# A change to a kernel

A Trainium2 kernel in raw Bass. Each change is traced through the code before it is run; then its result is given, and at the end why.

## The inputs

From the reference program:

~~~python
kernel_name = 'mk_xattn_ffn_d1_seqx_r4_aa7a8a'
~~~

The reference program's inputs, by name, type and shape:

~~~text
x: float32 [4, 512, 512]
ctx_2048: float32 [4, 512, 512]
L0_xattn_ln_w: float32 [512]
L0_xattn_ln_b: float32 [512]
L0_xattn_wq: float32 [2048, 512]
L0_xattn_wq_scale: float32 []
L0_xattn_q_in_scale: float32 [512]
L0_xattn_wqx: float32 [2048, 512]
L0_xattn_wqx_scale: float32 []
L0_xattn_qx_in_scale: float32 [512]
L0_xattn_wk: float32 [1024, 512]
L0_xattn_wk_scale: float32 []
L0_xattn_k_in_scale: float32 [512]
L0_xattn_wv: float32 [1024, 512]
L0_xattn_wv_scale: float32 []
L0_xattn_v_in_scale: float32 [512]
L0_xattn_w_kv_x: float32 [2048, 512]
L0_xattn_qln_w: float32 [128]
L0_xattn_qln_b: float32 [128]
L0_xattn_kln_w: float32 [128]
L0_xattn_kln_b: float32 [128]
L0_xattn_qxln_w: float32 [128]
L0_xattn_qxln_b: float32 [128]
L0_xattn_kxln_w: float32 [128]
L0_xattn_kxln_b: float32 [128]
L0_xattn_wproj: float32 [512, 4096]
L0_xattn_proj_w_scale: float32 []
L0_xattn_proj_in_scale: float32 []
L0_xattn_proj_smooth: float32 [4096]
L0_ffn_wq_gate: int32 [1408, 512]
L0_ffn_s_gate: float32 [1408]
L0_ffn_wq_up: int32 [1408, 512]
L0_ffn_s_up: float32 [1408]
L0_ffn_wq_down: int32 [512, 1408]
L0_ffn_s_down: float32 [512]
~~~

## The kernel

This version passes the check below. Parts that the changes do not touch are left out, as marked.

~~~python
import itertools
from contextlib import ExitStack
import numpy as np
import concourse.bass as bass
from concourse import mybir
F32 = mybir.dt.float32
BF16 = mybir.dt.bfloat16
I16 = mybir.dt.int16
I32 = mybir.dt.int32
ALU = mybir.AluOpType
ACT = mybir.ActivationFunctionType
AX_X = mybir.AxisListType.X
P = 128
B, T, DM = 4, 512, 512
NTOK = B * T
G, D = 8, 128
HPG = 2
NH = G * HPG
CH = DM // P
TT = T // P
HID = 1408
HC = HID // P
SETS = 4
GW = 8 * D
WP_HALF = 2 * NH // 2
HEADS = 2 * HPG
UNITS = HEADS * TT
TILES = 2 * TT
# ... lines 29 to 36 left out
PT_BUFS = 4
FREE = 1
# ... lines 39 to 42 left out
for _name, _n in (("ln_w", CH), ("ln_b", CH), ("in_scale", SETS * CH), ("w_scale", SETS), ("qln_w", 1), ("qln_b", 1),
                  ("qxln_w", 1), ("qxln_b", 1), ("kln_w", 1), ("kln_b", 1), ("kxln_w", 1), ("kxln_b", 1),
                  ("s_gate", HC), ("s_up", HC), ("proj_in", 1), ("proj_w", 1), ("smooth", G * HEADS)):
    COLS[_name] = (sum(n for _, n in COLS.values()), _n)
NCOLS = sum(n for _, n in COLS.values())
def block_kernel(nc, x, ctx_t, w_group, w_proj, w_ffn, cols, s_down, out):
    x_tiles = x.rearrange("(b t p) d -> b p t d", b=B, p=P)
    out_tiles = out.rearrange("(b t p) d -> b t p d", b=B, p=P)
    ctx_chunks = ctx_t.rearrange("(c p) t -> p c t", p=P)
# ... lines 52 to 58 stand in the diff
            return stack.enter_context(nc.sbuf_tensor(name, shape, dt))
        def psum(name):
            return stack.enter_context(nc.psum_tensor(name, [P, 512], F32))
        def sem(name):
# ... lines 63 to 70 stand in the diff
        w_raw = sb("w_raw", [P, 2 * GW], F32)
        ident = sb("ident", [P, P], F32)
        col = sb("col", [P, NCOLS], F32)
        wscale = sb("wscale", [P, CH * 8], F32)
        qscaled = sb("qscaled", [P, 6], F32)
        pscale = sb("pscale", [P, 1], F32)
        centre = sb("centre", [P, 8], F32)
        minus_half = sb("minus_half", [P, TT], F32)
        stats = sb("stats", [P, TT, 6], F32)
        moments = sb("moments", [P, TT, 2], F32)
        spread = sb("spread", [P, TT], F32)
        neg_mean = sb("neg_mean", [P, TT], F32)
        rstd = sb("rstd", [P, TT], F32)
        shift = sb("shift", [P, TT], F32)
        w_sum = sb("w_sum", [P, 8], F32)
        w_mean = sb("w_mean", [P, 8], F32)
# ... lines 87 to 93 stand in the diff
        class Carve:
            def __init__(self, region):
# ... lines 96 to 107 left out
        def c_(name, i=0, n=1):
            at = COLS[name][0] + i
            return col[:, at:at + n]
# ... lines 111 to 113 left out
        carve = Carve(wide)
# ... lines 115 to 126 left out
        carve = home(0)
# ... lines 128 to 131 left out
        carve = home(2 * RB)
# ... lines 133 to 144 left out
        carve = Carve(local)
        carve.at = 2 * 2 * 2 * 3 * T + 2 * 2 * TT * D
# ... lines 147 to 150 left out
        carve = Carve(local)
        qk_hi = carve([2, 2, 3, T], BF16)
        qk_lo = carve([2, 2, 3, T], BF16)
        v_lo = carve([2, 2, TT, D], BF16)
        pp = carve([PP_BUFS, 2, T], BF16)
        p_exp = carve([2, T], F32)
        y = carve([2, T], BF16)
        carve.at += T
        summed = carve([T], BF16)
# ... lines 160 to 166 stand in the diff
        x1 = carve([2 * TT * DM], F32)
        z3 = carve([TT, DM], F32)
# ... lines 169 to 174 left out
        ps_s = [psum(f"ps_s{i}") for i in range(2)]
# ... lines 176 to 178 left out
        ps_o = [psum(f"ps_o{i}") for i in range(2)]
        ps_zt = [ps_qt, ps_y]
        IN_BANKS = [*ps_o, ps_y]
        ps_up = ps_o
        EARLY_BANKS = [*ps_pj, ps_qt]
        OUT_BANKS = [*EARLY_BANKS, ps_s[1]]
        START_BANKS = [*ps_pj, *ps_s]
        def raw(c):
            return w_raw[:, bass.ds((c % 2) * GW, GW)]
# ... lines 188 to 196 stand in the diff
        const_ready = sem("const_ready")
        scales_ready = sem("scales_ready")
# ... lines 199 to 220 left out
        proj_done = sem("proj_done")
        sq_done = sem("sq_done")
        vhi_done = sem("vhi_done")
        vlo_done = sem("vlo_done")
        red_done = sem("red_done")
# ... lines 226 to 229 left out
        qklo_done = sem("qklo_done")
        s_done = sem("s_done")
# ... lines 232 to 240 stand in the diff
        mag_done = sem("mag_done")
        total_done = sem("total_done")
        clipped = sem("clipped")
        heads_done = sem("heads_done")
        heads_stored = sem("heads_stored")
# ... lines 246 to 279 left out
        GU_AT = G * HEADS * DM
# ... lines 281 to 284 left out
        FFN_CUT = -(-(CH * 2 * HID + HC * DM) // FFN_CASTS)
        SLOTS = B * UNITS
# ... lines 287 to 297 stand in the diff
                      "hi1": (13, 23, 34, 44), "lo": (14, 24, 36, 46)}
        PREP = {"sums": 3, "scale0": 6, "scale1": 7, "scale2": 10, "scale3": 11, "hi0": 14, "hi1": 14, "lo": 15}
        PREP_BASE = (-20, -4, 12, 28)
# ... lines 301 to 308 stand in the diff
        OUT_FIRST = HEADS_FIRST + 2
        NEXT_HEADS, NEXT_CLIP = SLOTS + 3, SLOTS + 7
        SUM_SLOTS = (SLOTS + 6, SLOTS + 6, SLOTS + 8)
# ... lines 312 to 315 left out
        LAST_AT = SLOTS * (G - 1)
        TAIL_AT = [LAST_AT - SLOTS + 52 + 2 * n for n in range(WP_PIECES // 2)]
        TAIL_AT += [LAST_AT + 4 + 19 * n // 10 for n in range(GU_DONE - WP_PIECES // 2)]
        TAIL_AT += [LAST_AT + SLOTS + 6 + n for n in range(WD_PIECES)]
# ... lines 320 to 332 left out
        def unit_at(slot, lag, first):
            u = slot - lag
            return [u] if u < SLOTS and (u >= 0 or not first) else []
        def head_at(slot, lag, first):
            u = slot - lag - (TT - 1)
            return [u // TT] if u % TT == 0 and u < SLOTS and (u >= 0 or not first) else []
# ... lines 339 to 346 left out
        def prep_at(g, slot, step):
            at = SLOTS * g + slot
            found = [CH + c for c in range(CH) if at == FIRST_PREP[step][c]]
            return found + [CH * t + c for t in range(2, G) for c in range(CH)
                            if at == SLOTS * (t - 1) + PREP_BASE[c] + PREP[step]]
        def load_at(n):
            return FIRST_LOADS.get(n, SLOTS * (n // CH - 1) + LOAD_BASE[n % CH])
        def tile_place(k):
            return (k // TILES + 1) % 2, k % TILES
# ... lines 356 to 358 left out
        def at_start(t):
            return isinstance(t, int) and t < TILES
        HEAD_OF_TURN = (2, 0, 1)
# ... lines 362 to 369 stand in the diff
            if n < WP_PIECES:
# ... lines 371 to 378 left out
            end = min(at + GW, HC * DM)
            return packed[:, WD_AT + at:WD_AT + end], wd.rearrange("p c n -> p (c n)")[:, at:end]
        def home_free(n):
            if n < WP_PIECES // 2:
                return GROUP_TILES * (G - 1)
            if n < X_DONE:
                return GROUP_TILES * (G - 1) + TILES
# ... lines 386 to 392 left out
        def _(sp):
            for first in (w_loaded, heads_stored, *out_stored):
                sp.sem_inc(first, 16 * FREE)
# ... lines 396 to 400 left out
            def load_weights(c):
                if c >= 2:
                    sp.wait_ge(w_loaded, 16 * (c - 1 + FREE))
# ... lines 404 to 415 left out
            load_weights(0)
# ... lines 417 to 428 stand in the diff
                load_ctx(b)
            def load_half(n, half):
# ... lines 431 to 433 left out
                at = slice(half * (GW // 2), (half + 1) * (GW // 2))
# ... lines 435 to 438 left out
            def tail_load(n):
                src, dst = tail_piece(n)
# ... lines 441 to 443 left out
                sp.wait_ge(proj_done, home_free(n))
                if n >= 2:
                    sp.wait_ge(tail_in[n % 2], 16 * (n // 2))
                sp.dma_start(dst, src).then_inc(tail_in[n % 2], 16)
            def load_heads(p):
                if p == 0:
                    sp.wait_ge(proj_done, GROUP_TILES * G)
                    sp.wait_ge(heads_stored, 16 * (GROUP_HEADS * (G - 1) + HEADS + FREE))
# ... lines 452 to 456 left out
            def load_next_heads(half):
                if half == 0:
                    sp.wait_ge(heads_stored, 16 * (GROUP_HEADS * (G - 1) + 2 * HEADS + FREE))
# ... lines 460 to 463 left out
            def group(g, first, last):
                for slot in slots(last):
                    for u in unit_at(slot, TURN_LAG, first):
# ... lines 467 to 473 stand in the diff
                    for n, half in itertools.product(range(CH + EARLY_LOADS, CH * G), range(2)):
                        if SLOTS * g + slot == load_at(n) + HALF_STEP * half:
                            load_half(n, half)
                    if SLOTS * g + slot in TAIL_AT:
                        tail_load(TAIL_AT.index(SLOTS * g + slot))
                    if last and HEADS_FIRST <= slot < HEADS_FIRST + HEADS_PIECES:
# ... lines 480 to 503 stand in the diff
            sp.dma_start(sdown[:], s_down).then_inc(sdown_in, 16)
            def store(b, tt):
                sp.wait_ge(out_ready, TT * b + tt + 1)
                dst = out_tiles[b, tt] if isinstance(b, int) else out_tiles[bass.ds(b, 1), tt].rearrange("o p d -> (o p) d")
                sp.dma_start(dst, y_out[:, tt % 2]).then_inc(out_stored[tt % 2], 16)
            sp.wait_ge(heads_stored, 16 * (GROUP_HEADS * G + FREE))
            with sp.Fori(1, B) as b:
                sp.wait_ge(pj_done, TT * b)
                sp.dma_start(heads_in.rearrange("p g h t -> p g (h t)"),
                             heads_dram[bass.ds(b, 1)].rearrange("o g p n -> p (o g) n")).then_inc(heads_back, 16)
                sp.wait_ge(x1_done, TT * b)
                sp.dma_start(x_res[:], x_tiles[bass.ds(b, 1)].rearrange("o p t d -> (o p) t d")).then_inc(x_back, 16)
# ... lines 516 to 519 left out
            for stored in out_stored:
                sp.wait_ge(stored, 16 * (B * TT // 2 + FREE))
        @block.tensor
        def _(pe):
            mm, tr = nc.tensor.matmul, nc.tensor.transpose
# ... lines 525 to 540 left out
            def project(b, i, half, par, t):
                c0 = i % TT
                tok = slice(c0 * P, (c0 + 1) * P)
                dst = tile_bank(i, t)
# ... lines 545 to 549 left out
                cross = i >= TT
# ... lines 551 to 563 left out
                if half == 1:
                    last.then_inc(proj_done, 1)
# ... lines 566 to 570 left out
            def turn_qk(q, j, n, tiles):
# ... lines 572 to 575 left out
                for i in range(TT):
                    last = tr(ps_qt[:, i * P:(i + 1) * P], qn[:, q % 2 * TT + i, h * D:(h + 1) * D], ident[:])
# ... lines 578 to 580 left out
            for i in range(TILES):
# ... lines 582 to 588 left out
            turn_in(B - 1, CH - 1)
            turn_qk(0, 1, 1, TT)
# ... lines 591 to 610 stand in the diff
                        turns = GROUP_TURNS * g + 3 * (2 * b + cross)
                        if qt == 0:
                            pe.wait_ge(qklo_done, turns + 1)
                            pe.wait_ge(full_done, turns + 2 + hh)
                        if not first or u >= 2:
                            pe.wait_ge(exp_done, SLOTS * g + u - 1)
                        qs = slice(qt * P, (qt + 1) * P)
                        q_h, q_l = qk_hi[:, b % 2, cross, hh, qs], qk_lo[:, b % 2, cross, hh, qs]
                        k_h, k_l = qk_hi[:, b % 2, cross, 2], qk_lo[:, b % 2, cross, 2]
                        mm(ps_s[u % 2][:], q_h, k_h, start=True, stop=False)
                        mm(ps_s[u % 2][:], q_h, k_l, start=False, stop=False)
                        if qt == 0:
                            pe.wait_ge(qklo_done, turns + 2 + hh)
                        mm(ps_s[u % 2][:], q_l, k_h, start=False, stop=True).then_inc(s_done, 1)
                    for q, j in turn_at(slot, 0, first, last):
                        turn_qk(q, j, GROUP_TURNS * g + 3 * (2 + q) + j, GROUP_TILES * g + TT * (3 + q))
                    for tt, f in out_list(slot) if last else ():
                        if tt == 0 and f == 0:
                            for landed, count in tail_waits(WP_PIECES):
                                pe.wait_ge(landed, count)
                            pe.wait_ge(qn_done, GROUP_TILES * G)
# ... lines 632 to 635 left out
                        if tt == EARLY_TILES and f == 0:
                            pe.wait_ge(exp_done, SLOTS * G)
# ... lines 638 to 725 left out
        def _(act):
            a = nc.scalar.activation
            def weight_scale(c):
                act.wait_ge(w_step, 2 * (c + 1))
                for h in range(7):
                    head = raw(c)[:, h * D:(h + 1) * D]
# ... lines 732 to 734 left out
            def weight_hi(par, c, count, half=None):
                act.wait_ge(w_scaled, count)
                act.sem_inc(waited_act, 1)
                at, end = (half * GW // 2, (half + 1) * GW // 2) if half is not None else (0, GW)
# ... lines 739 to 758 left out
            def ctx_part(b):
                act.wait_ge(ctx_loaded, 16 * (b + 1))
                a(ctx_hi[b][:], ctx_in(b), ACT.Copy).then_inc(ctx_hi_done, 1)
# ... lines 762 to 779 left out
            def squares(i, t):
                act.wait_ge(proj_done, t + 1)
# ... lines 782 to 788 stand in the diff
                if not isinstance(t, int) or t >= TILES:
                    act.wait_ge(qt_done, turns)
                for h in range(3):
                    hs = slice(h * D, (h + 1) * D)
                    last = a(qn[:, i, hs], tile_bank(i, t)[:, hs], ACT.Copy, scale=head_rstd[:, i % 2, h:h + 1])
                last.then_inc(qn_done, 1)
            def qk_columns(q, j):
                cross = q % 2
                if j == 0:
                    return qscaled[:, 4 + cross:5 + cross], c_("kxln_b") if cross else c_("kln_b")
                return qscaled[:, 2 * cross:2 * cross + 1], qscaled[:, 2 * cross + 1:2 * cross + 2]
            def qk_high(q, j, n):
                act.wait_ge(qt_done, n + 1)
                b, cross = quad_place(q)
                w, bias = qk_columns(q, j)
                a(qk_hi[:, b, cross, HEAD_OF_TURN[j]], ps_qt[:], ACT.Identity, bias=bias, scale=w)
            def qk_whole(q, j, n):
                if not isinstance(n, int) or n >= 2:
                    act.wait_ge(qklo_done, n - 1)
                w, bias = qk_columns(q, j)
                a(qk_full[:, (q + j) % 2], ps_qt[:], ACT.Identity, bias=bias, scale=w).then_inc(full_done, 1)
# ... lines 810 to 848 left out
            act.wait_ge(xq_done, OPENING_PIECES)
            act.wait_ge(ctx_lo_done, CTX_DIRECT)
# ... lines 851 to 860 stand in the diff
                        for n in prep_at(g, slot, f"hi{half}"):
                            if n >= 2 * CH:
# ... lines 863 to 868 left out
                    for u in unit_at(slot, EXP_LAG, first):
# ... lines 870 to 876 stand in the diff
                            .then_inc(exp_done, 1)
                    for k in tile_at(slot, QN_LAG, first, last):
                        head_norm(tile_place(k)[1], GROUP_TILES * g + TILES + k, GROUP_TURNS * g + 3 * (1 + k // TT))
# ... lines 880 to 883 left out
            def finish(b):
                for tt in range(TT):
                    act.wait_ge(z3t_done, TT * b + tt + 1)
                    a(zt_hi[:, :, tt * P:(tt + 1) * P], ps_zt[tt % 2].rearrange("p (c t) -> p c t", c=CH), ACT.Copy)\
                        .then_inc(zthi_done, 1)
                def h_part(m):
                    act.wait_ge(hid_done, HC * b + m + 1)
                    a(h_hi[:, m], hid[:, m % 2], ACT.Copy).then_inc(hhi_done, 1)
                for m in range(HC):
# ... lines 893 to 895 left out
                    a(silu[:, m % 2], ps_pj[m % 2][:], ACT.Silu, scale=c_("s_gate", m)).then_inc(silu_done, 1)
# ... lines 897 to 902 left out
        def _(pool):
# ... lines 904 to 912 left out
            def cast(n):
                if n < WP_CASTS:
                    cols_of = slice(WP_CUT * n, WP_CUT * (n + 1))
                    src, dst = w_proj[:, cols_of], packed[:, cols_of]
                else:
                    at = FFN_CUT * (n - WP_CASTS)
                    end = min(at + FFN_CUT, CH * 2 * HID + HC * DM)
                    src, dst = w_ffn[:, at:end], packed[:, GU_AT + at:GU_AT + end]
                nc.gpsimd.dma_start(dst, src).then_inc(cast_out[n], 16)
            pool.wait_ge(const_ready, 2)
            power(0).then_inc(ln_rstd, 1)
            for b in range(1, B):
# ... lines 925 to 928 left out
                tt_(shift[:], neg_mean[:], rstd[:], ALU.mult).then_inc(ln_rstd, 1)
# ... lines 930 to 935 left out
            def qk_rest(q, j, n):
                pool.wait_ge(full_done, n + 1)
                b, cross = quad_place(q)
# ... lines 939 to 949 left out
            def group(g, first, last):
                for slot in slots(last):
                    for q, j in turn_at(slot, REST_LAG, first, last):
                        qk_rest(q, j, GROUP_TURNS * g + 3 * (2 + q) + j)
                    for u in unit_at(slot, LO_LAG, first):
                        pool.wait_ge(exp_done, SLOTS * g + u + 1)
                        tt_(pp[:, u % PP_BUFS, 1], p_exp[:, u % 2], pp[:, u % PP_BUFS, 0], ALU.subtract)\
                            .then_inc(plo_done, 1)
                    for k in tile_at(slot, VAR_LAG, first, last):
                        head_power(tile_place(k)[1], GROUP_TILES * g + TILES + k)
            for g in range(G):
                group(g, g == 0, g == G - 1)
            with pool.Fori(0, B) as b:
                power(B + b).then_inc(ln_rstd, 1)
                for m in range(HC):
                    pool.wait_ge(hhi_done, HC * b + m + 1)
                    tt_(h_lo[:, m], hid[:, m % 2], h_hi[:, m], ALU.subtract).then_inc(hlo_done, 1)
        @block.vector
# ... lines 968 to 980 stand in the diff
                v.tensor_scalar(qscaled[:, k:k + 1], c_(name), factor, None, ALU.mult)
# ... lines 982 to 984 left out
            v.memset(sq[:, :, D:D + 2], D * EPS)
            v.memset(wscale[:], 1.0).then_inc(ones_set, 1)
            dve.wait_ge(ones_set, 3)
            for s in range(SETS):
                sets = slice(s * CH, (s + 1) * CH)
                v.tensor_tensor(ln_scale[:, sets], c_("ln_w", 0, CH), rscale[:, sets], ALU.mult)
                v.tensor_tensor(ln_bias[:, sets], c_("ln_b", 0, CH), rscale[:, sets], ALU.mult)
            for k, s in ((0, 0), (1, 0), (2, 2), (3, 3), (4, 1), (5, 1)):
                last = v.tensor_scalar(wscale[:].rearrange("p (c k) -> p c k", k=8)[:, :, k], c_("in_scale", s * CH, CH),
                                       c_("w_scale", s), None, ALU.mult)
            last.then_inc(scales_ready, 1)
            dve.wait_ge(scales_ready, 1)
            for c in range(ACT_FIRST, CH):
                v.scalar_tensor_tensor(wcentre[:, 8 * c:8 * c + 8], wscale[:, 8 * c:8 * c + 8], -1.0, centre[:],
                                       ALU.mult, ALU.mult).then_inc(wcentre_set, 1)
            def weight_sums(c, count):
                if count <= 2:
                    if c == 1:
                        dve.wait_ge(w_second, 16)
                    else:
                        dve.wait_ge(w_loaded, 16 * (1 + FREE))
# ... lines 1006 to 1011 left out
                v.tensor_tensor(w_mean[:], w_sum[:], centre[:], ALU.mult).then_inc(w_step, 1)
            def weight_scale(c, piece, count):
                if piece == 0:
                    dve.wait_ge(w_step, 2 * count)
                for k in range(SCALE_CUTS[piece], SCALE_CUTS[piece + 1]):
                    head = raw(c)[:, k * D:(k + 1) * D]
# ... lines 1018 to 1024 left out
            def weight_lo(par, c, count):
# ... lines 1026 to 1028 left out
                v.tensor_tensor(lo, raw(c), hi, ALU.subtract).then_inc(w_ready, 1)
# ... lines 1030 to 1032 left out
            def ln_moments(n):
                dve.wait_ge(ln_step, LN_STEPS * n + TT)
                dve.sem_inc(waited_dve, 1)
# ... lines 1036 to 1040 left out
            def ln_twice_variance(n):
# ... lines 1042 to 1044 left out
                v.tensor_scalar(spread[:], moments[:, :, 1], 1.0 + EPS, EPS * EPS, ALU.mult, ALU.add).then_inc(ln_var, 1)
# ... lines 1046 to 1056 left out
            def quantise(n, b, c, wide_by, between={}):
# ... lines 1058 to 1067 left out
                v.tensor_scalar(magnitude, magnitude, MIN_BINADE, KEEP4, ALU.max, ALU.mult).then_inc(quant_step, 1)
# ... lines 1069 to 1075 left out
                v.tensor_tensor(val, val, magnitude, ALU.subtract).then_inc(xq_done, 1)
            def quantise_late(c, step):
# ... lines 1078 to 1084 left out
                if step == 1:
                    dve.wait_ge(xq_done, n)
                    dve.wait_ge(ctx_lo_done, ctx_pieces(CTX_DIRECT))
                    dve.sem_inc(waited_dve, 1)
                    v.tensor_scalar(magnitude.bitcast(I16), val.bitcast(I16), EXPONENT, None, ALU.bitwise_and)\
                        .then_inc(quant_step, 1)
                if step == 2:
                    v.tensor_scalar(magnitude, magnitude, MIN_BINADE, KEEP4, ALU.max, ALU.mult).then_inc(quant_step, 1)
                if step == 3:
                    v.tensor_tensor(val, val, magnitude, ALU.add).then_inc(quant_step, 1)
                if step == 4:
                    v.tensor_tensor(val, val, magnitude, ALU.subtract).then_inc(xq_done, 1)
# ... lines 1097 to 1108 left out
            def ctx_rest(b):
                dve.wait_ge(ctx_hi_done, b + 1)
                v.tensor_tensor(ctx_lo[b][:], ctx_in(b), ctx_hi[b][:], ALU.subtract).then_inc(ctx_lo_done, 1)
            def ctx_piece(b, c):
                dve.wait_ge(ctx_hi_done, b + 1)
                v.tensor_tensor(ctx_lo[b][:, c], ctx_in(b)[:, c], ctx_hi[b][:, c], ALU.subtract).then_inc(ctx_lo_done, 1)
            def head_squares(i, t):
                dve.wait_ge(sq_done, t + 1)
                v.tensor_reduce(sq_sum[:, i % 2, 0:3], sq[:, :, 0:D + 1], AX_X, ALU.add)\
                    .then_inc(red_done, 1)
# ... lines 1119 to 1125 stand in the diff
            def weight_shifts(c):
                dve.wait_ge(w_loaded, 16 * (c + FREE))
# ... lines 1128 to 1132 left out
                v.tensor_tensor(w_shift[:, 8 * (c % 2):8 * (c % 2) + 8], w_sum[:], wcentre[:, 8 * c:8 * c + 8], ALU.mult)\
# ... lines 1134 to 1180 left out
            def x1_at(b, tt):
# ... lines 1182 to 1184 left out
                return x1[:, bass.ds((b % 2) * (TT * DM) + tt * DM, DM)]
            def first_sum(tt):
# ... lines 1187 to 1190 left out
                v.scalar_tensor_tensor(x1_at(0, tt), OUT_BANKS[tt][:], pscale[:, 0:1], x_res[:, tt], ALU.mult, ALU.add)\
# ... lines 1192 to 1194 left out
            def first_norm():
# ... lines 1196 to 1198 left out
                for tt in range(TT):
                    v.tensor_scalar(z3[:, tt], x1_at(0, tt), moments[:, tt, 0:1], rstd[:, tt:tt + 1],
# ... lines 1201 to 1223 stand in the diff
                    for n, at in enumerate(LATE_SLOTS if first else ()):
                        if slot == at:
# ... lines 1226 to 1236 left out
                        view = early_heads.rearrange("p g h t -> p (g h t)")
                        v.tensor_scalar(view, view, FP8_MAX, -FP8_MAX, ALU.min, ALU.max).then_inc(early_clipped, 1)
# ... lines 1239 to 1245 stand in the diff
                        for n in prep_at(g, slot, f"scale{piece}"):
                            weight_scale(n % CH, piece, n + 1)
# ... lines 1248 to 1251 left out
                        weight_lo(n // CH % 2, n % CH, n + 1)
                    for n in range(X_DONE, GU_DONE):
# ... lines 1254 to 1260 stand in the diff
                        v.tensor_scalar(ps_y[:], ps_y[:, T // 2:T].bitcast(BF16), MIN_BINADE, MAX_BINADE, ALU.max, ALU.min).then_inc(mag_done, 1)
# ... lines 1262 to 1269 stand in the diff
                dve.wait_ge(x_back, 16 * b)
                for tt in range(TT):
                    dve.wait_ge(pj_done, TT * b + tt + 1)
                    v.scalar_tensor_tensor(x1_at(b, tt), banks[tt][:], pscale[:, 0:1], x_res[:, tt], ALU.mult, ALU.add)\
                        .then_inc(x1_done, 1)
                dve.wait_ge(x1_done, TT * (b + 1))
                dve.sem_inc(waited_dve, 1)
                layer_norm(B + b, lambda tt: x1_at(b, tt), z3)
            def output(b, tt):
                dve.wait_ge(down_done, TT * b + tt + 1)
                v.tensor_tensor(scaled[:, tt % 2], ps_s[tt % 2][:], sdown[:], ALU.mult).then_inc(scaled_done, 1)
                dve.wait_ge(scaled_done, TT * b + tt + 1)
                dve.wait_ge(out_stored[tt % 2], 16 * (TT // 2 * b + tt // 2 + FREE))
                v.tensor_tensor(y_out[:, tt % 2], scaled[:, tt % 2], x1_at(b, tt), ALU.add).then_inc(out_ready, 1)
            def z_rest(b, tt):
                dve.wait_ge(zthi_done, TT * b + tt + 1)
                dst = slice(tt * P, (tt + 1) * P)
                v.tensor_tensor(zt_lo[:, :, dst], ps_zt[tt % 2].rearrange("p (c t) -> p c t", c=CH), zt_hi[:, :, dst],
                                ALU.subtract).then_inc(ztlo_done, 1)
            def hidden(b, clip_next):
                for m in range(HC):
# ... lines 1291 to 1294 left out
                    v.scalar_tensor_tensor(hid[:, m % 2], ps_up[m % 2][:], c_("s_up", m), silu[:, m % 2],
                                           ALU.mult, ALU.mult).then_inc(hid_done, 1)
# ... lines 1297 to 1319 left out
            residual(B - 1, ps_s * 2)
# ... lines 1321 to 1324 left out
def kernel(**inputs):
# ... lines 1326 to 1328 left out
    xa = {k[len("L0_xattn_"):]: v for k, v in a.items() if k.startswith("L0_xattn_")}
    ff = {k[len("L0_ffn_"):]: v for k, v in a.items() if k.startswith("L0_ffn_")}
    def per_group(w, n):
        return w.reshape(G, n, DM).transpose(0, 2, 1)
    kvx = xa["w_kv_x"]
    w_group = np.concatenate([per_group(xa["wq"], 256), per_group(xa["wk"], 128), per_group(xa["wv"], 128),
# ... lines 1335 to 1341 stand in the diff
        return w.reshape(-1, P, w.shape[1]).transpose(1, 0, 2)
    def chunked(v):
        return v.reshape(-1, P).T
    parts = {
        "ln_w": chunked(xa["ln_w"]), "ln_b": chunked(xa["ln_b"]),
        "in_scale": np.concatenate([chunked(xa[f"{n}_in_scale"]) for n in ("q", "qx", "k", "v")], axis=1),
        "w_scale": np.concatenate([column(xa[f"w{n}_scale"]) for n in ("q", "qx", "k", "v")], axis=1),
        **{n: chunked(xa[n]) for n in ("qln_w", "qln_b", "qxln_w", "qxln_b", "kln_w", "kln_b", "kxln_w", "kxln_b")},
        "s_gate": chunked(ff["s_gate"]), "s_up": chunked(ff["s_up"]),
        "smooth": smooth, "proj_in": column(xa["proj_in_scale"]), "proj_w": column(xa["proj_w_scale"]),
    }
    arrays = {
        "x": a["x"].reshape(NTOK, DM),
        "ctx_t": a["ctx_2048"].reshape(NTOK, DM).T,
        "w_group": w_group,
        "w_proj": by_partition(w_proj).reshape(P, -1),
        "w_ffn": np.concatenate([by_partition(np.concatenate([ff["wq_gate"].T, ff["wq_up"].T], axis=1)).reshape(P, -1),
# ... lines 1359 to 1369 left out
~~~

## The check

Each version is built for the chip and then run in the instruction-level simulator with its race detector on. The run must end, and the outputs must be finite and agree with the reference within bounds. A version can fail by a data race, a semaphore race, a deadlock, NaN or inf, wrong values, a read of memory that it has not written, or a refusal by the build. The simulator fills memory that was never written with NaN and refuses most reads of bytes that still belong to an earlier tile.

## Change 1, to the kernel above

~~~diff
--- before.py
+++ after.py
@@ -52,7 +52,7 @@
     wg_chunks = w_group.rearrange("g (c p) n -> g c p n", p=P)
     heads_dram = nc.dram_tensor("quantised_heads", (B, G, P, HEADS * T), BF16, kind="Internal").ap()
     packed = nc.dram_tensor("packed_weights", (P, (G * HEADS + HC) * DM + CH * 2 * HID), BF16, kind="Internal").ap()
-    smooth_dram = nc.dram_tensor("inverse_smooth", (G, HEADS * D), F32, kind="Internal").ap()
+    sums_dram = nc.dram_tensor("inverse_sums", (G * B * HEADS, P * TT), F32, kind="Internal").ap()
     stack = ExitStack()
     with stack:
         def sb(name, shape, dt):
@@ -63,8 +63,8 @@
             return stack.enter_context(nc.semaphore(name))
         wide = sb("wide", [P, 65536], BF16)
         local = sb("local", [P, 38720], BF16)
-        v_hi = sb("v_hi", [P, 2, 2, TT, D + 2], BF16)
-        rsmooth = sb("rsmooth", [P, 2 * HEADS * D], F32)
+        v_hi = sb("v_hi", [P, 2, 2, TT, D], BF16)
+        inv_sums = sb("inv_sums", [P, 2, P * TT], F32)
         inv_smooth = sb("inv_smooth", [P, G * HEADS], F32)
         ln_scale = sb("ln_scale", [P, SETS * CH], F32)
         ln_bias = sb("ln_bias", [P, SETS * CH], F32)
@@ -87,7 +87,8 @@
         w_shift = sb("w_shift", [P, 2 * 8], F32)
         wcentre = sb("wcentre", [P, CH * 8], F32)
         neg_max = sb("neg_max", [P, 4], F32)
-        r_sum = sb("r_sum", [P, 4], F32)
+        r_sum = sb("r_sum", [P, 2, TT], F32)
+        r_inv = sb("r_inv", [P, 2, TT], F32)
         sq_sum = sb("sq_sum", [P, 2, 4], F32)
         head_rstd = sb("head_rstd", [P, 2, 4], F32)
         warm = sb("warm", [P, 1], F32)
@@ -160,7 +161,7 @@
         pt = carve([PT_BUFS, 2 * TT, P], BF16)
         qn = carve([TILES, 3 * D], F32)
         heads_n = carve([2, T], BF16)
-        heads_t = carve([HEADS, T], BF16)
+        carve.at += HEADS * T
         sq = carve([3, D + 2], F32)
         qk_full = carve([2, T], F32)
         carve = Carve(local)
@@ -188,9 +189,6 @@
         waited_act = sem("waited_act")
         waited_dve = sem("waited_dve")
         waited_sp = sem("waited_sp")
-        smooth_in = sem("smooth_in")
-        smooth_inverted = sem("smooth_inverted")
-        smooth_out = sem("smooth_out")
         cols_in = sem("cols_in")
         ident_zero = sem("ident_zero")
         ones_set = sem("ones_set")
@@ -232,9 +230,10 @@
         max_done = sem("max_done")
         exp_done = sem("exp_done")
         rsum_done = sem("rsum_done")
+        sums_out = [sem(f"sums_out{i}") for i in range(2)]
+        sums_in = [sem(f"sums_in{i}") for i in range(2)]
         plo_done = sem("plo_done")
         pt_landed = [sem(f"pt_landed{i}") for i in range(PT_BUFS)]
-        turned = [sem(f"turned{i}") for i in range(2)]
         pv_done = sem("pv_done")
         y_done = sem("y_done")
         binade_done = sem("binade_done")
@@ -287,11 +286,12 @@
         GROUP_TILES = B * TILES
         GROUP_HEADS = B * HEADS
         MAX_LAG, EXP_LAG, LO_LAG, TURN_LAG = 1, 1, 1, 3
-        PV_LAG, Y_LAG, HEAD_LAG, STORE_LAG = 5, 6, 10, 12
+        PV_LAG, STORE_LAG = 5, 12
+        SUM_LAG, SUM_OUT_LAG, SUM_IN_LAG = 2, 3, 5
         SQ_LAG, VAR_LAG, QN_LAG = 1, 1, 2
         QT_SLOTS = (10, 12, 14)
         QK_LAG, FULL_LAG, REST_LAG = 0, 1, 3
-        QUANT_LAG, QUANT_END_LAG = 6, 9
+        QUANT_LAG, QUANT_END_LAG = 8, 11
         SCALE_CUTS = (0, 1, 4, 5, 7)
         FIRST_PREP = {"sums": (6, 16, 26, 37), "scale0": (8, 18, 28, 38), "scale1": (9, 19, 29, 39),
                       "scale2": (10, 20, 31, 41), "scale3": (11, 21, 32, 42), "hi0": (12, 22, 33, 43),
@@ -301,8 +301,7 @@
         EARLY_LOADS, HALF_STEP = 2, 2
         LOAD_BASE = (-32, -16, 0, 16)
         FIRST_LOADS = {CH + 2: 19, CH + 3: 30, 2 * CH: 42, 2 * CH + 1: 52}
-        SMOOTH_SLOT = 36
-        UNIT_FREE = PV_LAG
+        HEAD_FREE = 2
         TAIL = 4 + STORE_LAG
         HEADS_FIRST, HEADS_PIECES = SLOTS - UNITS + 3, 2 * G
         CLIP_FIRST = HEADS_FIRST + 1
@@ -362,8 +361,9 @@
         GROUP_TURNS = 3 * GROUP_TILES // TT
         def quad_place(q):
             return (q // 2 + 1) % 2, q % 2
-        def smooth_rows_of(group_index, head):
-            return rsmooth[:, bass.ds((group_index % 2) * (HEADS * D) + head * D, D)]
+        def smooth_of(g, H):
+            at = (g + H // GROUP_HEADS) * HEADS + H % HEADS
+            return inv_smooth[:, at:at + 1]
         def tile_bank(i, t):
             return START_BANKS[i % len(START_BANKS)] if at_start(t) else ps_pj[i % 2]
         def tail_piece(n):
@@ -417,12 +417,8 @@
             load_weights(1)
             load_x(1)
             load_ctx(0)
-            sp.wait_ge(smooth_inverted, 1)
-            sp.dma_start(smooth_dram.rearrange("g (q n) -> (g q) n", n=G * HEADS), inv_smooth[:]).then_inc(smooth_out, 16)
             load_x(2)
             load_weights(2)
-            sp.wait_ge(smooth_out, 16)
-            sp.dma_start(rsmooth[:, 0:HEADS * D], smooth_dram[0].partition_broadcast(P)).then_inc(smooth_in, 16)
             load_x(3)
             load_weights(3)
             for b in range(1, B):
@@ -467,7 +463,7 @@
                         sp.wait_ge(plo_done, SLOTS * g + u + 1)
                         sp.sem_inc(waited_sp, 1)
                         if not first or u >= PT_BUFS:
-                            sp.wait_ge(pv_done, SLOTS * g + u - PT_BUFS + 1)
+                            sp.wait_ge(pv_done, SLOTS // 2 * g + (u - PT_BUFS) // 2 + 1)
                             sp.sem_inc(waited_sp, 1)
                         sp.dma_start_transpose(pt[:, u % PT_BUFS], pp[:, u % PP_BUFS].rearrange("p h t -> p (h t)"))\
                             .then_inc(pt_landed[u % PT_BUFS], 16)
@@ -480,24 +476,21 @@
                         load_heads(slot - HEADS_FIRST)
                     if last and NEXT_HEADS <= slot < NEXT_HEADS + 2:
                         load_next_heads(slot - NEXT_HEADS)
-                    if slot == SMOOTH_SLOT and not last:
-                        sp.wait_ge(y_done, SLOTS * g + UNIT_FREE)
-                        rows = smooth_dram[bass.ds(g + 1, 1)].rearrange("o n -> (o n)").partition_broadcast(P)
-                        sp.dma_start(rsmooth[:, bass.ds(((g + 1) % 2) * (HEADS * D), HEADS * D)], rows).then_inc(smooth_in, 16)
-                    for H in head_at(slot, HEAD_LAG, first):
+                    for H in head_at(slot, SUM_OUT_LAG, first):
+                        n = GROUP_HEADS * g + H
+                        sp.wait_ge(rsum_done, n + 1)
+                        sp.dma_start(sums_dram[n].rearrange("(p t) -> p t", t=TT), r_inv[:, H % 2]).then_inc(sums_out[H % 2], 16)
+                    for H in head_at(slot, SUM_IN_LAG, first):
+                        n = GROUP_HEADS * g + H
+                        sp.wait_ge(sums_out[H % 2], 16 * (n // 2 + 1))
+                        sp.wait_ge(y_done, n - 1 + HEAD_FREE)
+                        sp.dma_start(inv_sums[:, H % 2], sums_dram[n].partition_broadcast(P)).then_inc(sums_in[H % 2], 16)
+                    for H in head_at(slot, STORE_LAG, first):
                         sp.wait_ge(heads_done, GROUP_HEADS * g + H + 1)
-                        sp.sem_inc(waited_sp, 1)
-                        if not first or H >= HEADS:
-                            sp.wait_ge(heads_stored, 16 * (GROUP_HEADS * g + H - HEADS + 1 + FREE))
-                            sp.sem_inc(waited_sp, 1)
-                        sp.dma_start_transpose(heads_t[:, H % HEADS].rearrange("p (q s) -> p q s", s=P), heads_n[:, H % 2])\
-                            .then_inc(turned[H % 2], 16)
-                    for H in head_at(slot, STORE_LAG, first):
-                        sp.wait_ge(turned[H % 2], 16 * GROUP_HEADS // 2 * g + 16 * (H // 2 + 1))
                         sp.wait_ge(heads_stored, 16 * (GROUP_HEADS * g + H + FREE))
                         h = H % HEADS
                         dst = heads_dram[H // HEADS % B, g + H // GROUP_HEADS][:, h * T:(h + 1) * T]
-                        sp.dma_start(dst, heads_t[:, h]).then_inc(heads_stored, 16)
+                        sp.dma_start(dst, heads_n[:, H % 2]).then_inc(heads_stored, 16)
             for g in range(G):
                 group(g, g == 0, g == G - 1)
             sp.wait_ge(heads_done, B * HEADS * G)
@@ -591,20 +584,29 @@
             turn_qk(0, 2, 2, TT)
             for j in range(3):
                 turn_qk(1, j, 3 + j, TILES)
+            def values(u, start, end):
+                b, cross = u // UNITS, u // TT % HEADS // HPG
+                at = (u - 1) % TT * P
+                acc = ps_o[u // TT % 2][:, at:at + 2 * P]
+                pair = slice((u - 1) % PT_BUFS, (u - 1) % PT_BUFS + 2)
+                for tc in range(start, end):
+                    vh, vl = v_hi[:, b % 2, cross, tc], v_lo[:, b % 2, cross, tc]
+                    ph, pl = pt[:, pair, tc], pt[:, pair, TT + tc]
+                    mm(acc, vh, ph, start=(tc == 0), stop=False)
+                    mm(acc, vl, ph, start=False, stop=False)
+                    last = mm(acc, vh, pl, start=False, stop=(tc == TT - 1))
+                return last
             def group(g, first, last):
                 for slot in slots(last):
+                    for u in unit_at(slot, PV_LAG + 1, first):
+                        if u % 2 == 1:
+                            values(u, TT // 2, TT).then_inc(pv_done, 1)
                     for u in unit_at(slot, PV_LAG, first):
-                        b, cross = u // UNITS, u // TT % HEADS // HPG
-                        pe.wait_ge(pt_landed[u % PT_BUFS], 16 * SLOTS // PT_BUFS * g + 16 * (u // PT_BUFS + 1))
-                        pe.wait_ge(y_done, SLOTS * g + u - 1 + UNIT_FREE)
-                        acc = ps_o[u % 2][:, 0:D + 1]
-                        for tc in range(TT):
-                            vh, vl = v_hi[:, b % 2, cross, tc, 0:D + 1], v_lo[:, b % 2, cross, tc]
-                            ph, pl = pt[:, u % PT_BUFS, tc], pt[:, u % PT_BUFS, TT + tc]
-                            mm(acc, ph, vh, start=(tc == 0), stop=False)
-                            mm(acc[:, 0:D], ph, vl, start=False, stop=False)
-                            last_mm = mm(acc, pl, vh, start=False, stop=(tc == TT - 1))
-                        last_mm.then_inc(pv_done, 1)
+                        if u % 2 == 1:
+                            for i in (u - 1, u):
+                                pe.wait_ge(pt_landed[i % PT_BUFS], 16 * SLOTS // PT_BUFS * g + 16 * (i // PT_BUFS + 1))
+                            pe.wait_ge(y_done, GROUP_HEADS * g + u // TT - 1 + HEAD_FREE)
+                            values(u, 0, TT // 2)
                     for u in unit_at(slot, 0, first):
                         b, head, qt = u // UNITS, u // TT % HEADS, u % TT
                         cross, hh = head // HPG, head % HPG
@@ -782,7 +784,7 @@
                 act.wait_ge(red_done, t)
                 a(sq[:, :, 0:D], tile_bank(i, t)[:, 0:3 * D].rearrange("p (h d) -> p h d", h=3), ACT.Square).then_inc(sq_done, 1)
             def v_part(b, i, t):
-                a(v_hi[:, b % 2, i // TT, i % TT, 0:D], tile_bank(i, t)[:, 3 * D:4 * D], ACT.Copy).then_inc(vhi_done, 1)
+                a(v_hi[:, b % 2, i // TT, i % TT], tile_bank(i, t)[:, 3 * D:4 * D], ACT.Copy).then_inc(vhi_done, 1)
             def head_norm(i, t, turns):
                 act.wait_ge(vlo_done, t + 1)
                 act.wait_ge(rstd_done, t + 1)
@@ -851,10 +853,8 @@
             def group(g, first, last):
                 for slot in slots(last):
                     for k in tile_at(slot, SQ_LAG, first, last):
-                        b, i = tile_place(k)
-                        t = GROUP_TILES * g + TILES + k
+                        i, t = tile_place(k)[1], GROUP_TILES * g + TILES + k
                         squares(i, t)
-                        v_part(b, i, t)
                     for q, j in turn_at(slot, FULL_LAG, first, last):
                         qk_whole(q, j, GROUP_TURNS * g + 3 * (2 + q) + j)
                     for half in range(2 if first else 0):
@@ -870,7 +870,11 @@
                         act.wait_ge(max_done, SLOTS * g + u + 1)
                         if not first or u >= 2:
                             act.wait_ge(plo_done, SLOTS * g + u - 1)
-                        a(p_exp[:, u % 2], ps_s[u % 2][:], ACT.Exp, bias=neg_max[:, u % 4:u % 4 + 1])
+                        H, qt = u // TT, u % TT
+                        if qt == 0 and (not first or H >= 2):
+                            act.wait_ge(rsum_done, GROUP_HEADS * g + H - 1)
+                        a(p_exp[:, u % 2], ps_s[u % 2][:], ACT.Exp, bias=neg_max[:, u % 4:u % 4 + 1],
+                          accum_out=r_sum[:, H % 2, qt:qt + 1])
                         if not first or u >= PP_BUFS:
                             act.wait_ge(pt_landed[u % PT_BUFS], 16 * SLOTS // PT_BUFS * g + 16 * (u // PT_BUFS))
                         a(pp[:, u % PP_BUFS, 0], ps_s[u % 2][:], ACT.Exp, bias=neg_max[:, u % 4:u % 4 + 1])\
@@ -968,13 +972,12 @@
         def _(dve):
             v = nc.vector
             dve.sem_inc(w_ready, W_FREE)
-            dve.sem_inc(y_done, UNIT_FREE)
-            v.memset(v_hi[:, :, :, :, D:D + 2].rearrange("p a b c n -> p (a b c) n"), 1.0)
+            dve.sem_inc(y_done, HEAD_FREE)
             v.memset(centre[:], 1.0 / D).then_inc(ones_set, 1)
             dve.wait_ge(ones_set, 1)
             dve.wait_ge(cols_in, 16)
             v.reciprocal(rscale, c_("in_scale", 0, SETS * CH)).then_inc(ones_set, 1)
-            v.reciprocal(inv_smooth[:], c_("smooth", 0, G * HEADS)).then_inc(smooth_inverted, 1)
+            v.reciprocal(inv_smooth[:], c_("smooth", 0, G * HEADS))
             v.tensor_tensor(pscale[:], c_("proj_in"), c_("proj_w"), ALU.mult)
             for k, (name, factor) in enumerate((("qln_w", 1.0), ("qln_b", D ** -0.5), ("qxln_w", 1.0), ("qxln_b", D ** -0.5),
                                                 ("kln_w", D ** 0.5), ("kxln_w", D ** 0.5))):
@@ -1119,7 +1122,7 @@
             def v_rest(b, i, t):
                 dve.wait_ge(vhi_done, t + 1)
                 v.tensor_tensor(v_lo[:, b % 2, i // TT, i % TT], tile_bank(i, t)[:, 3 * D:4 * D],
-                                v_hi[:, b % 2, i // TT, i % TT, 0:D], ALU.subtract).then_inc(vlo_done, 1)
+                                v_hi[:, b % 2, i // TT, i % TT], ALU.subtract).then_inc(vlo_done, 1)
             def evacuate(i):
                 head_squares(i, i)
                 v_rest(0, i, i)
@@ -1201,23 +1204,16 @@
                                     ALU.subtract, ALU.mult).then_inc(first_z, 1)
             def group(g, first, last):
                 for slot in slots(last):
-                    for u in unit_at(slot, Y_LAG, first):
-                        dve.wait_ge(pv_done, SLOTS * g + u + 1)
-                        v.reciprocal(r_sum[:, u % 4:u % 4 + 1], ps_o[u % 2][:, D:D + 1]).then_inc(rsum_done, 1)
                     for u in unit_at(slot, MAX_LAG, first):
                         dve.wait_ge(s_done, SLOTS * g + u + 1)
                         v.tensor_reduce(neg_max[:, u % 4:u % 4 + 1], ps_s[u % 2][:], AX_X, ALU.max, negate=True)\
                             .then_inc(max_done, 1)
-                    for u in unit_at(slot, Y_LAG, first):
-                        H, qt = u // TT, u % TT
-                        dve.wait_ge(rsum_done, SLOTS * g + u + 1)
-                        if u % SLOTS == 0:
-                            dve.wait_ge(smooth_in, 16 * (g + u // SLOTS + 1))
-                        dve.sem_inc(waited_dve, 1)
-                        v.scalar_tensor_tensor(y[:, H % 2, qt * D:(qt + 1) * D], ps_o[u % 2][:, 0:D],
-                                               r_sum[:, u % 4:u % 4 + 1],
-                                               smooth_rows_of(g + H // GROUP_HEADS, H % HEADS), ALU.mult, ALU.mult)\
-                            .then_inc(y_done, 1)
+                    for H in head_at(slot, SUM_LAG, first):
+                        n = GROUP_HEADS * g + H
+                        dve.wait_ge(exp_done, TT * (n + 1))
+                        if n >= 2:
+                            dve.wait_ge(sums_out[H % 2], 16 * (n // 2))
+                        v.reciprocal(r_inv[:, H % 2], r_sum[:, H % 2]).then_inc(rsum_done, 1)
                     for n, at in enumerate(CTX_SLOTS if first else ()):
                         if slot == at:
                             ctx_piece(CTX_DIRECT + n // CH, n % CH)
@@ -1239,7 +1235,7 @@
                     for H in head_at(slot, QUANT_END_LAG, first):
                         dve.wait_ge(total_done, GROUP_HEADS * g + H + 1)
                         if not first or H >= 2:
-                            dve.wait_ge(turned[H % 2], 16 * GROUP_HEADS // 2 * g + 16 * (H // 2))
+                            dve.wait_ge(heads_stored, 16 * (GROUP_HEADS * g + H - 1 + FREE))
                         v.scalar_tensor_tensor(heads_n[:, H % 2], ps_y[:], -KEEP4, summed, ALU.mult, ALU.add)\
                             .then_inc(heads_done, 1)
                     for piece in range(len(SCALE_CUTS) - 1):
@@ -1254,7 +1250,14 @@
                         if SLOTS * g + slot == TAIL_AT[n] + OFFSET_LAG:
                             take_offset(n)
                     for H in head_at(slot, QUANT_LAG, first):
-                        dve.wait_ge(y_done, SLOTS * g + TT * (H + 1) + UNIT_FREE)
+                        n = GROUP_HEADS * g + H
+                        dve.wait_ge(pv_done, 2 * (n + 1))
+                        dve.wait_ge(sums_in[H % 2], 16 * (n // 2 + 1))
+                        v.scalar_tensor_tensor(y[:, H % 2].rearrange("p (t q) -> p t q", q=P),
+                                               ps_o[H % 2].rearrange("p (t q) -> p t q", q=P), smooth_of(g, H),
+                                               inv_sums[:, H % 2].rearrange("p (q t) -> p t q", t=TT), ALU.mult, ALU.mult)\
+                            .then_inc(y_done, 1)
+                        dve.wait_ge(y_done, n + 1 + HEAD_FREE)
                         v.tensor_scalar(ps_y[:, T // 2:T].bitcast(I32), y[:, H % 2].bitcast(I32), EXPONENT << 16 | EXPONENT, None,
                                         ALU.bitwise_and).then_inc(binade_done, 1)
                         dve.wait_ge(binade_done, GROUP_HEADS * g + H + 1)
@@ -1262,8 +1265,12 @@
                         dve.wait_ge(mag_done, GROUP_HEADS * g + H + 1)
                         v.scalar_tensor_tensor(summed, ps_y[:], KEEP4, y[:, H % 2], ALU.mult, ALU.add).then_inc(total_done, 1)
                     for k in tile_at(slot, VAR_LAG, first, last):
-                        head_squares(tile_place(k)[1], GROUP_TILES * g + TILES + k)
-                        v_rest(*tile_place(k), GROUP_TILES * g + TILES + k)
+                        b, i = tile_place(k)
+                        t = GROUP_TILES * g + TILES + k
+                        dve.wait_ge(proj_done, t + 1)
+                        v.tensor_copy(v_hi[:, b % 2, i // TT, i % TT], tile_bank(i, t)[:, 3 * D:4 * D]).then_inc(vhi_done, 1)
+                        head_squares(i, t)
+                        v_rest(b, i, t)
             for g in range(G):
                 group(g, g == 0, g == G - 1)
             def residual(b, banks):
@@ -1335,7 +1342,7 @@
                               per_group(xa["wqx"], 256), per_group(kvx[:G * D], 128), per_group(kvx[G * D:], 128)], axis=2)
     order = [f for g in range(G) for f in (2 * g, 2 * g + 1, NH + 2 * g, NH + 2 * g + 1)]
     w_proj = xa["wproj"].T.reshape(2 * NH, D, DM)[order].reshape(2 * NH * D, DM)
-    smooth = xa["proj_smooth"].reshape(2 * NH, D)[order].reshape(P, G * HEADS)
+    smooth = xa["proj_smooth"].reshape(2 * NH, D)[order].T
     def column(v):
         return np.broadcast_to(v.reshape(1, 1), (P, 1))
     def by_partition(w):
~~~

### Trace

1. Hunks in order:
- `smooth_dram` becomes `sums_dram` (128 rows of 512 fp32).
- `v_hi` loses 2 columns, and `rsmooth` (4096 B) becomes `inv_sums` (4096 B).
- `r_sum` is [P,2,4], and `r_inv` is new.
- The `heads_t` space is skipped. The smooth semaphores and `turned` go; `sums_out` and `sums_in` arrive.
- Lags: `SUM_LAG` 2, `SUM_OUT_LAG` 3, `SUM_IN_LAG` 5, `QUANT_LAG` 8, `QUANT_END_LAG` 11. `HEAD_FREE` is 2, and `smooth_of` is new.
- SP: smooth loads and head transposes leave. The `pv_done` wait is per pair, sums go out and in, and the store reads `heads_n`.
- PE: `values` builds [D, 256 queries] into `ps_o[u // TT % 2]`, in two halves.
- ACT: `v_part` leaves the group, and the exponential gets `accum_out`.
- DVE: the ones memset goes and `r_inv` is computed per head. `y` is per head, and the `v_hi` copy moves here.
- Host: `smooth` becomes a transpose, [128, 32] as before.

2. Are the PE shapes and indices right? For u=1, `at` = 0 and the pt pair is 0..1. For u=3, `at` = 256 and the pair is 2..3. For u=-1 in a later group, (-2)%4 = 2, the column is 256, and u//TT%2 = 1, matching head 15. The product is v.T @ p, giving D on partitions. The moving side is 2×128 columns and the output 256 fp32, inside a bank. `pt[:, pair, TT + tc]` is the low half of the transposed pp row.

3. Does `start` of the second pair spoil the first? Pair u=1 runs at PE slots 6 and 7, pair u=3 at slots 8 and 9. `first_mm` clears bits and not data, as the Trainium skill's PSUM page says, and the first pair is finished by then. The other accumulations between the halves use other banks. No harm.

4. pt reuse: SP waits `SLOTS // 2 * g + (u - PT_BUFS) // 2 + 1`. u=4 gives 1, u=5 gives 1, u=6 gives 2. u=-1 gives 32g-2, which is the pair holding unit -5. Could this wait for ever? SP slot 7 waits for the top of PE slot 7. PE slot 6 needs transposes 0 and 1 (SP slots 3 and 4) and `exp_done` 5, and the fifth exponential needs transpose 0. There is no cycle.

5. Row sums: ACT writes `r_sum[:, H % 2, qt]`. `exp_done` sits on the next ACT instruction, and DVE waits `TT * (n + 1)`. For reuse, head 2 waits `rsum_done` 1, so head 0 has been inverted. In group 1, H=0 waits 15, meaning heads 0..14. The last head n=127 uses row 127 of 128.

6. `r_inv`: n=2 waits `sums_out[0]` 16, n=3 waits `sums_out[1]` 16. The return DMA of n waits for 16*(n//2+1) and for `y_done` n+1, which with the initial 2 means heads through n-2. Only one DMA is in flight per semaphore. The DRAM read follows the full completion count, as needed.

7. `y`: DVE waits `pv_done` 2(n+1) and `sums_in`. DRAM holds q*4+t; the view `"p (q t) -> p t q"` reads q*4+t against column t*128+q. One tensor input is PSUM, one SBUF, and the output is bf16 SBUF, all legal. `smooth_of(1, -1)` gives column 3, correct for group 0 head 3. The reciprocal of `inv_smooth` lost its increment, but DVE later waits `ones_set` 3 from a later memset, which covers it. PE head n waits `y_done` n+1, so the bank's previous head is read out.

8. Quantising: head H at slot 4H+11, end at 4H+14, next head at 4H+15, so `ps_y` and `summed` are not doubled up. `heads_n` reuse waits `heads_stored` 16*n, which with the free 16 means n-1 heads are stored. The last store is at slot 75 of a tail ending at 80. `ps_y` is later `ps_zt[1]`; its first writer's wait is left out.

9. `v_hi` overwrite: could PE still read it? The copy waits `proj_done`, from PE in program order. The cross reads of batch 0 end at PE slot 21; the spacing of `QT_SLOTS` suggests the matching tiles come near slot 24, but `tile_at` is left out.

10. What else reads that tile's bank? DVE now does `dve.wait_ge(proj_done, t + 1)` then `v.tensor_copy(v_hi..., tile_bank(i, t)[:, 3 * D:4 * D])`. ACT does `act.wait_ge(proj_done, t + 1)`, `act.wait_ge(red_done, t)`, then Square from `tile_bank(i, t)[:, 0:3 * D]`. Take t=8, i=0: both read `ps_pj[0]`. `red_done` 8 belongs to earlier tiles. `SQ_LAG` and `VAR_LAG` are both 1, so both engines come to it in the same slot.

11. Is there an edge between them? `sq_done` is waited only in `head_squares`, after the copy is issued. ACT waits `vlo_done` only in `head_norm`, after squares. So neither read is ordered against the other. Before the change, ACT did squares and then `v_part`; DVE's first read of the bank came after `vhi_done`, and ACT's next after `vlo_done`, so the bank never had two readers. The PSUM page says ScalarE and VectorE reads in one bank × quadrant collide, disjoint columns included. All 128 partitions are touched. This recurs on every group tile.

12. Does step 11 touch the values? Both are reads of disjoint columns, so a checker looking only for overlapping writes would accept them. A checker that follows the bank rule would not. `vhi_done` itself is ordered if the opening's `v_rest` waits cover tiles 0..7; part of that opening is left out.

13. Weighing: counters, views, PSUM groups and the sums round trip close on printed lines. What remains is the unordered ACT and DVE reading of one `ps_pj` bank from t=8 on. It would be met early in group 0. The forecast is a PSUM bank conflict, with real doubt over whether read against read is reported.

Verdict before the run: it fails with a data race (chance of passing: 46 in 100).

### Result

The version failed with a data race.

~~~text
PsumBankConflict: PSUM bank conflict (core 0): Activation READ(ps_pj0) and the earlier DVE READ(ps_pj0) both use PSUM bank 2, partitions 0-31, and nothing orders them: the earlier instruction is DVE instruction #168 and engine Activation is only synchronized with DVE instructions through #165.
Prior Instruction I-27090 : DVE TensorCopy wait:S[proj_done]>=9 out=[dt.bfloat16@v_hi_set+1024:[[2048, 128], [1, 128]]] in=[dt.float32@ps_pj0_set+384:[[512, 128], [1, 128]]]  update:S[vhi_done]++1
Current Instruction I-19017 : ACT Activation wait:S[red_done]>=8 out=[dt.float32@local_set+17920:[[19360, 128], [130, 3], [1, 128]]] in=[dt.float32@ps_pj0_set:[[512, 128], [1, 384]], 0, 1, 0] func=ActivationFunctionType.Square  update:S[sq_done]++1
~~~

## Trying a fix

Steps 10 and 11 found it. DVE #168, the TensorCopy waiting `proj_done` 9, and Activation I-17's neighbour I-19017, the Square waiting `red_done` 8, both read `ps_pj0`, bank 2, for t=8. Activation knows DVE only through #165. The copy must wait for `sq_done` t + 1.

~~~diff
--- before.py
+++ after.py
@@ -1268,5 +1268,5 @@
                         b, i = tile_place(k)
                         t = GROUP_TILES * g + TILES + k
-                        dve.wait_ge(proj_done, t + 1)
+                        dve.wait_ge(sq_done, t + 1)
                         v.tensor_copy(v_hi[:, b % 2, i // TT, i % TT], tile_bank(i, t)[:, 3 * D:4 * D]).then_inc(vhi_done, 1)
                         head_squares(i, t)
~~~

`squares` waits for `proj_done` before it raises `sq_done`, so the new wait still covers the projection and the old readers of `v_hi`. The next ACT read of the bank waits for `vlo_done`, after both DVE reads. No cycle arises, because `head_squares` already took this wait in the same place. The remaining risk is a second fault in the new sums, the stores or the left-out users of `ps_y` and `ps_o`; a pass is more likely than not. Chance of passing: 72 in 100.

The patched version passed the check.

The pass confirms that waiting for `sq_done` closes the conflict and that the sums round trip and stores raise nothing here; it was not run on a chip. It cures the fault, giving up only the overlap of the copy with the Square. The cause's "Activation I-17's neighbour" is false: the message has no I-17, and the Square is I-19017 itself.

## Why change 1 failed

The deciding rule comes from the message and from the Trainium skill's PSUM page: two engines on one bank and quadrant collide, even read against read on disjoint columns. Before the change, ACT did the Square and then `v_part`, DVE first read the bank after `vhi_done`, and ACT read it again after `vlo_done`. On the chip a collision raises `PSUM_COLLISION`, and colliding readers mostly get wrong data, so a run whose two reads overlap would be harmed (not run).

The trace in hindsight. The forecast was right. Steps 10 and 11 decided it, and both hold. The doubt in steps 12 and 13, whether read against read is reported, is settled: it is. The patched version, which differs only in one wait, also shows that the check raises nothing there on the `v_hi` overwrite of step 9 and the reuse of `ps_y` in step 8. It raises nothing on the `vhi_done` order of step 12 either, but its new wait on ACT's `sq_done` itself puts the opening's `v_part` increments before the copy's, so that point stays open for the failing version. Those rested on left-out lines: `tile_at`, part of the opening, and the first `ps_zt` writer's wait. Step 4's need for transpose 0 also rested on an unprinted `PP_BUFS`.

To carry over. When a PSUM access moves to another engine, list every other engine's reads and writes of that bank in the same quadrants, and find what orders each pair, by one wait or through a chain of them. A wait on the matmul that filled the bank orders neither reader against the other, and disjoint columns do not help.
